# A change to a kernel

A Trainium2 kernel in raw Bass. Each change is traced through the code before it is run; then its result is given, and at the end why.

## The inputs

From the reference program:

~~~python
kernel_name = 'mk_vit_tower_d4_tok_img1024_r4_341d21'
~~~

The reference program's inputs, by name, type and shape:

~~~text
x: float32 [16, 3, 96, 96]
L0_tok_ln1_w: float32 [768]
L0_tok_ln1_b: float32 [768]
L0_tok_lin_w: float32 [768, 256]
L0_tok_lin_b: float32 [256]
L0_tok_ln2_w: float32 [256]
L0_tok_ln2_b: float32 [256]
L0_tok_pos_embedding: float32 [1, 37, 256]
L0_tok_cls_token: float32 [1, 1, 256]
L0_attn_qkv_w: float32 [768, 256]
L0_attn_qkv_b: float32 [768]
L0_attn_proj_w: float32 [256, 256]
L0_attn_proj_b: float32 [256]
L0_attn_rel_pos_emb: float32 [511, 256]
L0_ffn_Ws: float32 [256, 8]
L0_ffn_bs: float32 [8]
L0_ffn_Wg: float32 [8, 256, 688]
L0_ffn_Wu: float32 [8, 256, 688]
L0_ffn_Wd: float32 [8, 688, 256]
L1_attn_Wq: float32 [256, 256]
L1_attn_Wk: float32 [256, 256]
L1_attn_Wv: float32 [256, 256]
L1_attn_Wo: float32 [256, 256]
L1_attn_lq1: float32 [8]
L1_attn_lk1: float32 [8]
L1_attn_lq2: float32 [8]
L1_attn_lk2: float32 [8]
L1_attn_rms_w: float32 [16]
L1_ffn_gate_w: float32 [16, 256]
L1_ffn_expert_bias: float32 [16]
L1_ffn_w1: float32 [16, 256, 256]
L1_ffn_w2: float32 [16, 256, 256]
L1_ffn_w3: float32 [16, 256, 256]
L1_ffn_sw1: float32 [256, 256]
L1_ffn_sw2: float32 [256, 256]
L1_ffn_sw3: float32 [256, 256]
L2_attn_Wq: float32 [256, 1024]
L2_attn_Wk: float32 [256, 1024]
L2_attn_Wv: float32 [256, 1024]
L2_attn_Wo: float32 [1024, 256]
L2_attn_null_k: float32 [1, 16, 1, 64]
L2_attn_null_v: float32 [1, 16, 1, 64]
L2_attn_logit_scale: float32 [16]
L2_ffn_router_weight: float32 [64, 256]
L2_ffn_expert_bias: float32 [64]
L2_ffn_w1: float32 [64, 256, 128]
L2_ffn_w2: float32 [64, 128, 256]
L2_ffn_sw1: float32 [512, 256]
L2_ffn_sw2: float32 [256, 512]
L3_attn_Wq: float32 [256, 256]
L3_attn_Wv: float32 [256, 256]
L3_attn_Wo: float32 [256, 256]
L3_attn_Wg: float32 [256, 256]
L3_attn_beta: float32 [16]
L3_attn_ln_gamma: float32 [256]
L3_attn_ln_beta: float32 [256]
L3_ffn_gate_w: float32 [256, 16]
L3_ffn_gate_b: float32 [16]
L3_ffn_w1: float32 [16, 256, 352]
L3_ffn_b1: float32 [16, 352]
L3_ffn_w3: float32 [16, 256, 352]
L3_ffn_b3: float32 [16, 352]
L3_ffn_w2: float32 [16, 352, 256]
L3_ffn_b2: float32 [16, 256]
L3_ffn_sw1: float32 [256, 704]
L3_ffn_sb1: float32 [704]
L3_ffn_sw3: float32 [256, 704]
L3_ffn_sb3: float32 [704]
L3_ffn_sw2: float32 [704, 256]
L3_ffn_sb2: float32 [256]
~~~

## The kernel

This version passes the check below. Parts that the changes do not touch are left out, as marked.

~~~python
from contextlib import ExitStack
import numpy as np
import concourse.bass as bass
from concourse import mybir
ALU = mybir.AluOpType
ACT = mybir.ActivationFunctionType
AX = mybir.AxisListType
F32 = mybir.dt.float32
F32R = mybir.dt.float32r
BF16 = mybir.dt.bfloat16
P = 128
B, T, D = 16, 37, 256
N = B * T
HN = N // 2
NPAD = 640
TT = NPAD // P
PB = B * (T - 1)
HP = PB // 2
PD = 768
PK = PD // P
KD = D // P
H = 16
OFFSETS = 2 * T - 1
EPS = 1e-5
BANK = 512
MASKED = -1.0e30
SENTINEL = -3.0e38
TAKEN = -2.0e38
LAMBDA_INIT = 0.8 - 0.6 * float(np.exp(-0.3 * 12))
RING = 4
CAPACITY = 2 * ((512 * 6 + 63) // 64)
# ... lines 32 to 34 left out
        self.chunks = H * dv // P
# ... lines 36 to 43 left out
        self.at = sum(len(a.steps) for a in before)
        self.groups_at = sum(a.groups for a in before)
ATT = []
for dv_, keys_, subs_ in ((16, T, 1), (16, T, 2), (64, T + 1, 1)):
    ATT.append(AttentionPlan(dv_, keys_, subs_, list(ATT)))
class ExpertPlan:
    def __init__(self, e, k, f, shared, glu, bias, before):
# ... lines 51 to 56 left out
        self.chunks = self.whole + self.tails
# ... lines 58 to 60 left out
        self.peeled = peeled
        self.segments = [(0, peeled, False)]
        for start, end, final in ((peeled, self.whole, not self.tails), (self.whole, self.chunks, True)):
            looped = max(0, end - start - (1 if final else 0)) // RING * RING
            if looped:
                self.segments.append((start, looped, True))
            if end - start - looped > 0:
                self.segments.append((start + looped, end - start - looped, False))
        self.ungated = [-(-max(0, self.shared_chunks - s) // RING) for s in range(RING)]
        self.up_cols = (4 if glu else 2) * P
# ... lines 71 to 73 left out
        self.at = sum(2 * m.chunks for m in before)
# ... lines 75 to 78 left out
MOE = []
for fields_ in ((8, 2, 688, 0, True, False), (16, 4, 256, 256, True, False),
                (64, 6, 128, 512, False, False), (16, 2, 352, 704, True, True)):
    MOE.append(ExpertPlan(*fields_, list(MOE)))
E_ALL = sum(m.e for m in MOE)
W_MAX = max(m.width for m in MOE)
class NormPlan:
    def __init__(self, n, src, out, after, cols=N, kc=KD, ones="mean_d", w=None, b=None):
        self.n, self.src, self.out, self.after, self.cols = n, src, out, after, cols
        self.kc, self.ones, self.w, self.b = kc, ones, w, b
        self.hc = cols // 2
        self.tiles = [(t, min(P, cols - t * P)) for t in range(TT)]
        self.pieces = [(0, 0, self.hc, 7, 0), (1, self.hc, 3 * P - self.hc, 7, self.hc),
                       (1, 3 * P, cols - 3 * P, 6, P)]
def packed(fields):
    at, out = 0, {}
    for name, width in fields:
        out[name] = (at, width)
        at += width
    return out, at
CONSTS, CONSTS_W = packed([
    ("ident", P), ("mean_d", P), ("mean_pd", P), ("eps", 8), ("head16", 8), ("head64", 2), ("sub", 2), ("shift", 104),
    ("stack37", H), ("stack38", H), ("causal37", T), ("causal38", T + 1)])
VECS, VECS_W = packed([
# ... lines 103 to 105 left out
    ("sb2", 2), ("router_b", E_ALL)])
WEIGHTS_LO, WEIGHTS_LO_W = packed([("lin", PK * D), ("qkv0", KD * 3 * D), ("o0", KD * D),
                                   ("qkv1", KD * 3 * D), ("o1", KD * D)])
WEIGHTS_2, WEIGHTS_2_W = packed([("qkv2", KD * 3 * 1024), ("o2", 8 * D)])
WEIGHTS_3, WEIGHTS_3_W = packed([("qkv3", KD * 3 * D), ("o3", KD * D)])
def vit_tower(nc, ins, out, last_stage=99):
    ctx = ExitStack()
    with ctx:
        sems = {}
        def sem(name):
            if name not in sems:
                sems[name] = ctx.enter_context(nc.semaphore(name))
            return sems[name]
        def sb(name, shape):
            return ctx.enter_context(nc.sbuf_tensor(name, shape, F32))
        def over(name, shape, at):
            return nc.alloc_sbuf_tensor_at(name, shape, F32R, offset=arena_at + at)
        def spread(ap, axis, n):
            ap = ap.unsqueeze(axis)
            shape = list(ap.shape)
            shape[axis] = n
            return ap.broadcast_to(shape)
        ps = ctx.enter_context(nc.psum_tensor("ps", [P, 8, BANK], F32))
        consts = sb("consts", [P, CONSTS_W])
        vecs = sb("vecs", [P, VECS_W])
        weights = sb("weights", [P, max(WEIGHTS_LO_W, WEIGHTS_2_W, WEIGHTS_3_W)])
        router_w = sb("router_w", [P, KD, E_ALL])
        b2 = sb("b2", [H, D])
        h = sb("h", [P, KD, N])
        xn = sb("xn", [P, KD, NPAD])
        arena_at = nc.sbuf_base
        arena = sb("arena", [P, 8 * 2 * B * (T + 1)])
        x_hi, x_lo = (over(n, [P, KD, N], 4 * KD * N * i) for i, n in enumerate(("x_hi", "x_lo")))
        split = {}
        for glu, slots, cols in ((True, 2, 6 * P), (False, 4, 4 * P)):
            split[glu] = [over(f"{n}{slots}", [P, slots, HN], 4 * (2 * KD * N + slots * HN * i))
                          for i, n in enumerate(("hid_hi", "hid_lo"))]
            split[glu] += [over(f"{n}{slots}", [P, RING, cols], 4 * (2 * KD * N + 2 * slots * HN + RING * cols * i))
                           for i, n in enumerate(("w_hi", "w_lo"))]
        q_raw = sb("q_raw", [P, 8 * NPAD])
        v_raw = sb("v_raw", [P, 8 * B * (T + 1)])
        k_ring = sb("k_ring", [P, 2, B * (T + 1)])
        v_stack = sb("v_stack", [P, 4, H * 65])
        scores = sb("scores", [P, 2, H * (T + 1)])
        probs = sb("probs", [P, 2, H * 64])
        row_max = sb("row_max", [P, 2, H])
        probs_t = sb("probs_t", [P, 8 * 2 * T + 27])
        sums_r = sb("sums_r", [P, 2, H])
        att_out = sb("att_out", [P, H * 64])
        att_tmp = sb("att_tmp", [P, H * 16])
        bias0 = sb("bias0", [P, H, T])
        small = sb("small", [P, 96])
        std = sb("std", [P, TT])
        rstd = sb("rstd", [P, TT])
        rms = sb("rms", [P, B // 4 * H])
        act_scratch = sb("act_scratch", [P, 1])
        w_ring = sb("w_ring", [P, RING, W_MAX])
        g_ring = sb("g_ring", [P, RING, N])
        g_tail = sb("g_tail", [P, N])
        router = {n: sb(f"r_{n}", [P, TT, 72]) for n in ("raw", "logit", "hit", "gate")}
        top8 = sb("top8", [P, TT, 8])
        r_small = sb("r_small", [P, 3, TT])
        gates_t = sb("gates_t", [P, NPAD])
        chosen_t = sb("chosen_t", [P, NPAD])
        def const(name):
            at, w = CONSTS[name]
            return consts[:, at:at + w]
        def vec(name, i=0, n=1):
            at = VECS[name][0] + i
            return vecs[:, at:at + n]
        def region(fields, name, k):
            at, w = fields[name]
            return weights[:, at:at + w].rearrange("p (k n) -> p k n", k=k)
        att_w = {0: (region(WEIGHTS_LO, "qkv0", KD), region(WEIGHTS_LO, "o0", KD)),
                 1: (region(WEIGHTS_LO, "qkv1", KD), region(WEIGHTS_LO, "o1", KD)),
                 2: (region(WEIGHTS_2, "qkv2", KD), region(WEIGHTS_2, "o2", 8)),
# ... lines 182 to 201 left out
        def v_view(a):
            return v_raw[:, 0:a.chunks * B * a.keys].rearrange("p (m b s) -> p m b s", m=a.chunks, b=B)
        def k_view(a, slot):
            return k_ring[:, slot, 0:B * a.keys].rearrange("p (b s) -> p b s", b=B)
        def kblk_view(a):
            return arena[:, 0:H * B * a.keys].rearrange("p (m j b s) -> p m j b s", m=a.chunks, j=a.hpc, b=B)
        v_raw_free = v_raw[:, 2 * B * (T + 1):]
        def stack_view(a, slot):
            return v_stack[:, slot, 0:H * (a.dv + 1)].rearrange("p (h d) -> p h d", h=H)
        def stack_parts(a, p, r, odd):
            S, slot = a.keys, 2 * (p % 2)
            rows = slice(64 * odd, 64 * odd + S)
            if a.chunks == 2:
                src = ps[0:S, 4, :].rearrange("p (i h e d) -> p i h e d", i=2, e=2, d=a.dv)[:, :, :, odd, :]
                dst = v_stack[:, slot:slot + 2, 0:H * (a.dv + 1)].rearrange("p i (h e d) -> p i h e d", e=2, d=a.dv + 1)
                return src, dst[rows, :, :, odd, 0:a.dv]
            img, half = divmod(r, 2)
            src = ps[0:S, 4, :].rearrange("p (h e d) -> p h e d", e=2, d=a.dv)[:, :, odd, :]
            dst = stack_view(a, slot + img).rearrange("p (h e) d -> p h e d", e=2)
            return src, dst[rows, 4 * half:4 * half + 4, odd, 0:a.dv]
        def out_view(l, p):
            if l == 1:
                return g_ring[:, :, :].rearrange("p r n -> p (r n)")[:, p * D:(p + 1) * D]
            return att_out[:, 0:ATT[l].chunks * P]
        out_bank = {0: 7, 1: 6, 2: 2}
        def value_banks(l, s):
            return 5 + s % 2 if l == 0 else 5
        def stack_mask(a):
            return const("stack37" if a.keys == T else "stack38")
        gate_rows = {l: nc.dram_tensor(f"gate_rows{l}", [m.whole + H, N], F32, kind="Internal").ap()
                     for l, m in enumerate(MOE)}
        def chunk_walk(eng, m, body):
            for first, count, looped in m.segments:
                if looped:
                    with eng.Fori(0, count // RING) as i:
                        for j in range(RING):
                            body(i * RING + (first + j), first + j, i)
                else:
                    for c in range(first, first + count):
                        body(c, c, 0)
        norms = [NormPlan("patch", patches, None, ("patches_in1", 16), PB, PK, "mean_pd"),
                 NormPlan("embed", embed, None, ("embed_done", 4), PB)]
        for l in range(4):
            norms.append(NormPlan(f"att{l}", h, xn, ("h_embed", 1) if l == 0 else (f"h_moe{l - 1}", 4)))
            if l == 3:
                norms.append(NormPlan("ema", mixed, normed3, ("mixed", 1), w="gamma", b="ln_beta"))
            norms.append(NormPlan(f"moe{l}", h, xn, (f"h_att{l}", 4)))
        for at, s in enumerate(norms):
# ... lines 250 to 256 left out
        def _(sp):
# ... lines 258 to 268 left out
            for l, m in enumerate(MOE):
# ... lines 270 to 272 left out
                def load_weights(c, place, i):
                    slot = place % RING
                    sp.dma_start(w_ring[:, slot, 0:m.width], w_in[c]).then_inc(sem(f"w_in{slot}"), 16)
                def load_gate(c, place, i):
                    if place < m.whole:
                        slot = place % RING
                        row = gate_rows[l][bass.ds(c, 1), :].broadcast_to([P, N])
                        sp.dma_start(g_ring[:, slot, :], row).then_inc(sem(f"gate_in{slot}"), 16)
# ... lines 281 to 284 left out
                def load_next(c, place, i):
                    sp.wait_ge(sem("down_done"), m.at + i * (2 * RING) + 2 * (place - RING) + 2)
                    load_weights(c, place, i)
# ... lines 288 to 296 left out
                def stream(c, place, i):
                    if place >= max(RING, m.shared_chunks):
                        load_next(c, place, i)
                        load_gate(c, place, i)
                    if m.tails and place == m.peeled - 1:
                        for e in range(m.e):
                            r = m.tail_rows
                            row = gate_rows[l][m.shared_chunks + e:m.shared_chunks + e + 1, :].broadcast_to([r, N])
                            sp.dma_start(g_tail[e * r:(e + 1) * r, :], row).then_inc(sem(f"tail_in{l}"), 16)
# ... lines 306 to 316 left out
        def _(pe):
            def keep_busy(bank, n):
                busy = consts[:, 0:2 * P].bitcast(BF16)
                for _ in range(n):
                    pe.matmul(ps[:, bank, 0:BANK], busy[:, 0:P], busy, start=True, stop=True)
            def norm(s, filler=True):
                means(s)
                if filler:
                    keep_busy(3, 6)
                variances(s, filler)
            def means(s):
                for t in range(2):
                    pe.wait_ge(sem(s.after[0]), s.after[1] if s.src is not h else max(1, s.after[1] * (t + 1) // 2))
                    for k in range(s.kc):
                        mm = pe.matmul(ps[:, 4 + t, 0:s.hc], const(s.ones), s.src[:, k, t * s.hc:(t + 1) * s.hc],
                                       start=(k == 0), stop=(k == s.kc - 1))
                    mm.then_inc(sem("mean"), 1)
            def variances(s, filler=False):
                for t, rows in s.tiles:
                    if t in (0, 2):
# ... lines 337 to 344 left out
                for t, rows in s.tiles:
                    bank, col = (7, t * P) if t < 3 else (6, (t - 2) * P)
                    mm = pe.matmul(ps[:, bank, col:col + rows], rstd[0:rows, t:t + 1].broadcast_to([rows, P]),
                                   ident[0:rows, 0:rows], start=True, stop=True)
                    if t in (2, TT - 1):
                        mm.then_inc(sem("rstd_spread"), 1)
            def project(l, w, chunks):
                pe.wait_ge(sem(f"att_w{0 if l == 1 else l}"), 16)
                pe.wait_ge(sem(f"normed_att{l}"), 2)
                j = 0
                for m in range(3 * chunks):
                    for t in range(2):
                        if j >= 8:
                            pe.wait_ge(sem(f"proj_out{l}_{j % 2}"), (j - 8) // 2 + 1)
                        for k in range(KD):
                            mm = pe.matmul(ps[:, j % 8, 0:HN], w[:, k, m * P:(m + 1) * P],
                                           xn[:, k, t * HN:(t + 1) * HN], start=(k == 0), stop=(k == KD - 1))
                        mm.then_inc(sem(f"proj{l}"), 1)
                        j += 1
            def attention(l):
                a = ATT[l]
                w_qkv, w_o = att_w[l]
                project(l, w_qkv, a.chunks)
                kb, vv, S = kblk_view(a), v_view(a), a.keys
                pe.wait_ge(sem("q_pad"), l + 1)
                for par in range(2):
                    pe.wait_ge(sem(f"proj_out{l}_{par}"), 3 * a.chunks)
                keep_busy(2, 10 if l < 2 else 1)
                pe.wait_ge(sem(f"kblk_chunk_v{l}"), a.chunks)
                pe.wait_ge(sem(f"kblk_chunk_s{l}"), a.chunks)
                def score(s):
                    p, i = a.steps[s]
# ... lines 377 to 388 left out
                def stack(p, r):
                    if p * a.rounds + r >= 1:
                        pe.wait_ge(sem(f"stacked_even{l}"), p * a.rounds + r)
                        pe.wait_ge(sem(f"stacked_odd{l}"), p * a.rounds + r)
                    for n in range(4):
                        img, m = divmod(4 * r + n, a.chunks)
                        mm = pe.transpose(ps[0:S, 4, n * P:(n + 1) * P], vv[:, m, 2 * p + img, :], ident)
                    mm.then_inc(sem(f"stack{l}"), 1)
                def turn_out(g):
                    if l == 1:
                        pe.wait_ge(sem("rms_normed"), g + 1)
                    else:
                        pe.wait_ge(sem("summed"), a.at + g + 1)
                    if g:
                        pe.wait_ge(sem("out_copied"), a.groups_at + g)
                    for n in range(a.group):
                        for m in range(a.chunks):
                            dst = ps[:, out_bank[l] + n // 2 + m // 4, (2 * n % 4 + m % 4) * P:(2 * n % 4 + m % 4 + 1) * P]
                            mm = pe.transpose(dst, out_view(l, g * a.group + n)[:, m * P:(m + 1) * P], ident)
                    mm.then_inc(sem("turned"), 1)
                def turn_probs(s):
                    p, i = a.steps[s]
                    pe.wait_ge(sem("exped"), a.at + s + 1)
                    if s >= 1:
                        pe.wait_ge(sem("probs_copied"), a.at + s)
                    if l == 2 and s >= 2:
                        pe.wait_ge(sem("out_copied"), a.groups_at + s - 1)
                    for g in range(8):
                        mm = pe.transpose(ps[:, 2 + g // 4, (g % 4) * P:(g % 4 + 1) * P],
                                          probs[:, s % 2, g * P:(g + 1) * P], ident)
                    mm.then_inc(sem("probs_turned"), 1)
# ... lines 420 to 470 left out
            def output(l, w_o, chunks, src, after):
                pe.wait_ge(sem(after[0]), after[1])
                for t in range(2):
                    for m in range(KD):
                        for k in range(chunks):
                            mm = pe.matmul(ps[:, 4 + 2 * m + t, 0:HN], w_o[:, k, m * P:(m + 1) * P],
                                           src[:, k, t * HN:(t + 1) * HN], start=(k == 0), stop=(k == chunks - 1))
                        mm.then_inc(sem("out_proj"), 1)
            def route(l):
                m = MOE[l]
                pe.wait_ge(sem(f"normed_moe{l}"), 2)
                if l == 0:
                    pe.wait_ge(sem("router_w_in"), 32)
                for t in range(TT):
                    for k in range(KD):
                        mm = pe.matmul(ps[:, 0, t * m.e:(t + 1) * m.e], xn[:, k, t * P:(t + 1) * P],
                                       router_w[:, k, m.col:m.col + m.e], start=(k == 0), stop=(k == KD - 1))
                mm.then_inc(sem("logits"), 1)
            def turn_gates(l):
                m = MOE[l]
                pe.wait_ge(sem("gated"), l + 1)
                for n, src in enumerate([router["gate"], router["hit"]][:2 if l == 2 else 1]):
                    for t in range(TT):
                        mm = pe.transpose(ps[0:m.e, 2 * n + t // 4, (t % 4) * P:(t % 4 + 1) * P],
                                          src[:, t, 0:m.e], ident)
                mm.then_inc(sem("gates_turned"), 1)
# ... lines 497 to 500 left out
                def bank_of(place, t):
                    return 4 + 2 * t if m.glu else 4 + 2 * (place % 2) + t
                def split_product(dst, w_at, slot, xh, xl, first, last, **kw):
                    wh, wl = w_hi[:, slot, w_at:w_at + P], w_lo[:, slot, w_at:w_at + P]
                    pe.matmul(dst, wh, xh, start=first, stop=False, **kw)
                    pe.matmul(dst, wh, xl, start=False, stop=False, **kw)
                    return pe.matmul(dst, wl, xh, start=False, stop=last, **kw)
# ... lines 508 to 526 left out
                def down(place, i, t):
                    slot = place % RING
                    hid = (2 * place + t) % m.slots
                    if 2 * place + t == 0:
                        pe.wait_ge(sem("gates_ready"), l + 1)
                    pe.wait_ge(sem("hid_lo_done"), m.at + i * (2 * RING) + 2 * place + t + 1)
                    for d in range(KD):
                        mm = split_product(ps[:, 2 * d + t, 0:HN], m.up_cols + d * P, slot, hid_hi[:, hid, :],
                                           hid_lo[:, hid, :], place == 0,
                                           2 * place + t >= total - 2 and not m.bias, skip_group_check=True)
                    mm.then_inc(sem("down_done"), 1)
                def down_of(place, t, i):
                    u = 2 * place + t - m.lag
                    if u >= 0:
                        down(u // 2, i, u % 2)
                def body(c, place, i):
                    for t in range(2):
                        up(place, i, t)
                        if 2 * place + t == m.lag - 1:
                            turn_gates(l)
                        down_of(place, t, i)
# ... lines 548 to 592 left out
            for l in range(4):
# ... lines 594 to 598 left out
                else:
                    project(3, att_w[3][0], KD)
                    norm(norm_of["ema"], filler=False)
                    output(3, att_w[3][1], KD, mixed, ("ema_gated", 1))
                if last_stage < 2 * l + 2:
                    break
# ... lines 605 to 608 left out
        def _(act):
            loaded = [0]
            def load_table(func):
                if loaded[0]:
                    act.wait_ge(sem("table_loaded"), loaded[0])
                loaded[0] += 1
                act.activation(act_scratch[:, :], ident[:, 0:1], func).then_inc(sem("table_loaded"), 1)
            def norm(s, after=None):
                load_table(ACT.Sqrt)
                squares(s)
                deviations(s)
                if after is not None:
                    load_table(after)
            def squares(s):
                for t in range(2):
                    act.wait_ge(sem("centred"), s.at + t + 1)
                    cols = slice(t * s.hc, (t + 1) * s.hc)
                    act.activation(s.sq[:, :, cols], s.cen[:, :, cols], ACT.Square).then_inc(sem("square"), 1)
            def deviations(s):
                act.wait_ge(sem("var"), s.index + 1)
                rows = s.tiles[-1][1]
                act.activation(std[:, 0:TT - 1], ps[:, 6, 0:TT - 1], ACT.Sqrt, bias=eps_col)
                act.activation(std[0:rows, TT - 1:TT], ps[0:rows, 6, TT - 1:TT], ACT.Sqrt,
                               bias=eps_col[0:rows]).then_inc(sem("std"), 1)
            def from_proj(l, j):
                act.wait_ge(sem(f"proj{l}"), j + 1)
            def attention(l):
                a = ATT[l]
                S = a.keys
                if l == 0:
                    act.wait_ge(sem("q_bias_scaled"), 1)
                for j in range(0, 6 * a.chunks, 2):
                    kind, m = divmod(j // 2, a.chunks)
                    from_proj(l, j)
                    src = ps[:, j % 8, 0:HN]
                    imgs = src.rearrange("p (b s) -> p b s", b=B // 2)
                    done = sem(f"proj_out{l}_0")
                    if kind == 0 and l == 0:
                        act.activation(q_all[:, m, 0:HN], src, ACT.Identity, bias=small[:, m:m + 1],
                                       scale=0.25).then_inc(done, 1)
                    elif kind == 0 and l == 1:
                        if m == 0:
                            act.wait_ge(sem("sub_scaled"), 1)
                        act.activation(q_all[:, m, 0:HN], src, ACT.Identity, scale=small[:, 8:9])
                        act.activation(q_all[:, 2 + m, 0:HN], src, ACT.Identity, scale=small[:, 9:10]).then_inc(done, 1)
                    elif kind == 0:
                        if m == 0:
                            act.wait_ge(sem("logit_scale_ready"), 1)
                        act.activation(q_all[:, m, 0:HN], src, ACT.Identity, scale=small[:, 24 + m:25 + m]).then_inc(done, 1)
                    elif kind == 1:
                        if m >= 2:
                            act.wait_ge(sem(f"kblk_chunk_v{l}"), m - 1)
                            act.wait_ge(sem(f"kblk_chunk_s{l}"), m - 1)
                        bias = vec("k_b", m) if l == 0 else 0.0
                        act.activation(k_view(a, m % 2)[:, 0:B // 2, 0:T], imgs, ACT.Identity, bias=bias).then_inc(done, 1)
                    else:
                        bias = vec("v_b", m) if l == 0 else 0.0
                        act.activation(v_view(a)[:, m, 0:B // 2, 0:T], imgs, ACT.Identity, bias=bias).then_inc(done, 1)
                    if kind == 1:
                        act.wait_ge(sem(f"k_chunk{l}"), m + 1)
                        act.wait_ge(sem(f"proj_out{l}_0"), a.chunks + m + 1)
                        hm = const("head16" if a.dv == 16 else "head64")
                        heads = range(1, a.hpc, 3)
                        for jh in heads:
                            ins_ = act.activation(kblk_view(a)[:, m, jh], k_view(a, m % 2), ACT.Copy, scale=hm[:, jh:jh + 1])
                        ins_.then_inc(sem(f"kblk_chunk_s{l}"), 1)
                def stack_even(p, rounds):
                    for r in rounds:
                        act.wait_ge(sem(f"stack{l}"), p * a.rounds + r + 1)
                        if p >= 2:
                            act.wait_ge(sem("valued"), a.at + (p - 1) * a.subs)
                        src, dst = stack_parts(a, p, r, 0)
                        act.activation(dst, src, ACT.Copy).then_inc(sem(f"stacked_even{l}"), 1)
                def exponentials(s):
                    act.wait_ge(sem("shifted"), a.at + s + 1)
                    if s >= 2:
                        act.wait_ge(sem("probs_turned"), a.at + s - 1)
                    act.activation(probs[:, s % 2, :].rearrange("p (h k) -> p h k", h=H)[:, :, 0:S],
                                   scores[:, s % 2, 0:H * S].rearrange("p (h s) -> p h s", h=H),
                                   ACT.Exp).then_inc(sem("exped"), 1)
                act.wait_ge(sem("stack_ones"), l + 1)
                stack_even(0, range(a.rounds))
                exponentials(0)
                for s, (p, i) in enumerate(a.steps):
                    stacks = s + 1 < len(a.steps) and a.steps[s + 1][1] == 0
                    if s + 1 < len(a.steps):
                        exponentials(s + 1)
# ... lines 696 to 701 left out
                    src = ps[:, 2:4, :].rearrange("p b (g i t) -> p (b g) i t", g=4, i=2)
                    act.activation(pt, src[:, :, :, 0:T], ACT.Copy).then_inc(sem("probs_copied"), 1)
                    if l == 1 and s - 1 in a.turn_at:
                        root_mean_square(a.turn_at.index(s - 1))
                    if stacks:
# ... lines 707 to 715 left out
            def root_mean_square(g):
                act.wait_ge(sem("mean_square"), g + 1)
                act.activation(rms[:, :], rms[:, :], ACT.Sqrt).then_inc(sem("rms_ready"), 1)
            def copy_out(l, a, g):
                act.wait_ge(sem("turned"), a.groups_at + g + 1)
                for n in range(a.group):
                    p = g * a.group + n
                    bank = out_bank[l] + n // 2
                    src = ps[:, bank:bank + a.chunks // 4 + 1, :].rearrange("p b (m i t) -> p (b m) i t", m=4, i=2)
                    at = 2 * n % 4
                    src = src[:, at:at + a.chunks, :, 0:T]
                    dst = q_all[:, 0:a.chunks, 2 * p * T:2 * (p + 1) * T].rearrange("p m (i t) -> p m i t", i=2)
                    ins_ = act.activation(dst, src, ACT.Copy, scale=small[:, 10:11] if l == 1 else 1.0)
                ins_.then_inc(sem("out_copied"), 1)
            def route(l):
                m = MOE[l]
                if l == 2:
                    act.wait_ge(sem("logits"), l + 1)
                    src = ps[:, 0, 0:TT * m.e].rearrange("p (t e) -> p t e", t=TT)
                    act.activation(router["raw"][:, :, 0:m.e], src, ACT.Sigmoid).then_inc(sem("sigmoid2"), 1)
                else:
                    act.wait_ge(sem(f"raw_shifted{l}"), 1)
                    act.activation(router["gate"][:, :, 0:m.e], router["gate"][:, :, 0:m.e], ACT.Exp).then_inc(sem(f"raw_exp{l}"), 1)
            def split_weights(l, place, i):
                m = MOE[l]
                w_hi = split[m.glu][2]
                slot = place % RING
                act.wait_ge(sem(f"w_in{slot}"), i * 16 + 16 * (place // RING + 1 + m.weights_at[slot]))
                if place >= RING:
                    act.wait_ge(sem("down_done"), m.at + i * (2 * RING) + 2 * (place - RING) + 2)
                act.activation(w_hi[:, slot, 0:m.split_cols], w_ring[:, slot, 0:m.split_cols],
                               ACT.Copy).then_inc(sem("w_hi_done"), 1)
            def experts(l):
                m = MOE[l]
                func = ACT.Silu if m.glu else ACT.Gelu_apprx_tanh
                hid_hi = split[m.glu][0]
                def high_part(i, u):
                    unit = m.at + i * (2 * RING) + u
                    act.wait_ge(sem("hidden_done"), unit + 1)
                    if u >= m.slots:
                        act.wait_ge(sem("down_done"), unit - m.slots + 1)
                    act.activation(hid_hi[:, u % m.slots, :], hidden[:, u % 2, :], ACT.Copy).then_inc(sem("hid_hi_done"), 1)
                def body(c, place, i):
                    for t in range(2):
# ... lines 760 to 783 left out
            for n, (t, at, width, bank, col) in enumerate(s.pieces):
                act.wait_ge(sem("rstd_spread"), t + 1)
                act.activation(rstd_rows[:, at:at + width], ps[:, bank, col:col + width], ACT.Copy).then_inc(sem("rstd_out"), 1)
            for n in range(2 * KD):
                t, m = divmod(n, KD)
# ... lines 789 to 797 left out
            for l in range(4):
# ... lines 799 to 803 left out
                else:
                    for j in range(0, 12, 2):
# ... lines 806 to 808 left out
                        act.activation(dst[:, m, 0:HN], ps[:, j % 8, 0:HN],
                                       ACT.Silu if kind == 2 else ACT.Copy).then_inc(sem("proj_out3_0"), 1)
                    for m in range(KD):
                        j = 9 + 2 * m
# ... lines 813 to 818 left out
                for t in range(2):
                    cols = slice(t * HN, (t + 1) * HN)
                    act.wait_ge(sem(f"normed_moe{l}"), t + 1)
                    act.activation(x_hi[:, :, cols], xn[:, :, cols], ACT.Copy).then_inc(sem("x_hi_done"), 1)
                split_weights(l, 0, 0)
                route(l)
# ... lines 825 to 827 left out
        def _(pool):
            pool.memset(xn[:, :, N:NPAD], 0.0).then_inc(sem("xn_pad"), 1)
            pool.memset(probs_t[:, :], 1.0).then_inc(sem("probs_t_pad"), 1)
            pool.memset(att_out[:, :], 0.0).then_inc(sem("att_out_pad"), 1)
            for l in range(4):
# ... lines 833 to 840 left out
                for s in range(len(a.steps) if a else 0):
                    S = a.keys
                    pool.wait_ge(sem("maxed"), a.at + s + 1)
                    sc = scores[:, s % 2, 0:H * S].rearrange("p (h s) -> p h s", h=H)
                    pool.tensor_tensor(sc, sc, spread(row_max[:, s % 2, :], 2, S), ALU.subtract).then_inc(sem("shifted"), 1)
        @block.vector
        def _(dve):
            chain = [0]
            def link(ins_):
                chain[0] += 1
                ins_.then_inc(sem("vector_chain"), 1)
                dve.wait_ge(sem("vector_chain"), chain[0])
            def centre(s):
                dve.wait_ge(sem(s.after[0]), s.after[1])
                for t in range(2):
                    cols = slice(t * s.hc, (t + 1) * s.hc)
                    dve.wait_ge(sem("mean"), s.at + t + 1)
                    dve.tensor_tensor(s.cen[:, :, cols], s.src[:, :, cols], spread(ps[:, 4 + t, 0:s.hc], 1, s.kc),
                                      ALU.subtract).then_inc(sem("centred"), 1)
            def reciprocals(s):
                rows = s.tiles[-1][1]
                dve.wait_ge(sem("std"), s.index + 1)
                dve.reciprocal(rstd[:, 0:TT - 1], std[:, 0:TT - 1])
                dve.reciprocal(rstd[0:rows, TT - 1:TT], std[0:rows, TT - 1:TT]).then_inc(sem("rstd_ready"), 1)
            def norm(s, done):
# ... lines 866 to 868 left out
                for t, at, width, bank, col in s.pieces:
                    cols = slice(at, at + width)
                    dve.wait_ge(sem("rstd_spread"), s.at + t + 1)
                    ins_ = dve.tensor_tensor(s.out[:, :, cols], s.cen[:, :, cols],
                                             spread(ps[:, bank, col:col + width], 1, s.kc), ALU.mult)
                    if s.w:
                        link(ins_)
                        for k in range(s.kc):
                            ins_ = dve.tensor_scalar(s.out[:, k, cols], s.out[:, k, cols], vec(s.w, k), vec(s.b, k),
                                                     ALU.mult, ALU.add)
                    if at != s.hc:
                        ins_.then_inc(sem(done), 1)
            def attention(l):
                a = ATT[l]
                S = a.keys
                dve.wait_ge(sem(f"normed_att{l}"), 2)
                dve.memset(q_all[:, 0:a.subs * a.chunks, N:NPAD], 0.0).then_inc(sem("q_pad"), 1)
                dve.wait_ge(sem("att_zeroed"), 2 * l + 2)
                ones = v_stack[:, :, 0:H * (a.dv + 1)].rearrange("p i (h d) -> p i h d", h=H)[:, :, :, a.dv]
                dve.tensor_copy(ones, spread(stack_mask(a), 1, 4)).then_inc(sem("stack_ones"), 1)
                if l == 2:
                    for slot in range(2):
                        link(dve.memset(k_ring[:, slot, :], 0.0))
                    for m in range(a.chunks):
                        link(dve.tensor_copy(v_view(a)[:, m, :, T:S], spread(vec("null_v", m), 1, B)))
                    link(dve.tensor_scalar(small[:, 24:32], small[:, 32:40], 0.125, None, ALU.mult))
                    dve.tensor_copy(small[:, 92:93], small[:, 24:25]).then_inc(sem("logit_scale_ready"), 1)
                for j in range(1, 6 * a.chunks, 2):
                    kind, m = divmod(j // 2, a.chunks)
                    dve.wait_ge(sem(f"proj{l}"), j + 1)
                    src = ps[:, j % 8, 0:HN]
                    imgs = src.rearrange("p (b s) -> p b s", b=B // 2)
                    done = sem(f"proj_out{l}_1")
                    if kind == 0 and l == 0:
                        dve.tensor_scalar(q_all[:, m, HN:N], src, vec("q_b", m), 0.25, ALU.add, ALU.mult).then_inc(done, 1)
                    elif kind == 0 and l == 1:
                        for i in range(2):
                            ins_ = dve.tensor_scalar(q_all[:, 2 * i + m, HN:N], src, small[:, 8 + i:9 + i], None, ALU.mult)
                        ins_.then_inc(done, 1)
                    elif kind == 0:
                        dve.tensor_scalar(q_all[:, m, HN:N], src, small[:, 24 + m:25 + m], None, ALU.mult).then_inc(done, 1)
                    elif kind == 1:
                        if m >= 2:
                            dve.wait_ge(sem(f"kblk_chunk_v{l}"), m - 1)
                            dve.wait_ge(sem(f"kblk_chunk_s{l}"), m - 1)
# ... lines 914 to 924 left out
                        for jh in range(a.hpc):
                            if jh % 3 != 1:
                                ins_ = dve.tensor_scalar(kblk_view(a)[:, m, jh], k_view(a, m % 2), hm[:, jh:jh + 1], None, ALU.mult)
                                if first:
                                    ins_.then_inc(sem(f"k_chunk{l}"), 1)
                                    first = False
                                    last_ins = None
                                else:
                                    last_ins = ins_
                        if last_ins is not None:
                            last_ins.then_inc(sem(f"kblk_chunk_v{l}"), 1)
                        else:
# ... lines 937 to 958 left out
                def stack_odd(p, rounds):
                    for r in rounds:
                        dve.wait_ge(sem(f"stacked_even{l}"), p * a.rounds + r + 1)
                        if p >= 2:
                            dve.wait_ge(sem("valued"), a.at + (p - 1) * a.subs)
                        src, dst = stack_parts(a, p, r, 1)
                        dve.tensor_copy(dst, src).then_inc(sem(f"stacked_odd{l}"), 1)
                def summed(s):
                    p, i = a.steps[s]
                    d1 = a.dv + 1
                    dve.wait_ge(sem("valued"), a.at + s + 1)
                    if l != 1 and s >= 1:
                        dve.wait_ge(sem("turned"), a.groups_at + s)
                    if l == 2:
                        parts = [(ps[:, 5 + b, 0:n * d1].rearrange("p (h d) -> p h d", h=n), 6 * b, n)
                                 for b, n in enumerate((6, 6, 4))]
                    else:
                        parts = [(ps[:, value_banks(l, s), 0:H * d1].rearrange("p (h d) -> p h d", h=H), 0, H)]
# ... lines 977 to 990 left out
                def group_view(g):
                    return g_ring[:, :, :].rearrange("p r n -> p (r n)")[:, g * a.group * D:(g + 1) * a.group * D]
                def mean_square(g):
                    o = group_view(g)
                    sq = v_raw_free[:, 0:a.group * D]
                    link(dve.tensor_tensor(sq, o, o, ALU.mult))
                    link(dve.tensor_reduce(rms[:, :], sq.rearrange("p (h d) -> p h d", d=a.dv), AX.X, ALU.add))
                    dve.tensor_scalar(rms[:, :], rms[:, :], 1.0 / a.dv, EPS, ALU.mult, ALU.add).then_inc(sem("mean_square"), 1)
                def rms_norm(g):
                    o = group_view(g).rearrange("p (h d) -> p h d", d=a.dv)
                    dve.wait_ge(sem("rms_ready"), g + 1)
                    link(dve.reciprocal(rms[:, :], rms[:, :]))
                    dve.tensor_tensor(o, o, spread(rms[:, :], 2, a.dv), ALU.mult).then_inc(sem("rms_normed"), 1)
# ... lines 1004 to 1022 left out
            def residual(l, bias):
                for t in range(2):
                    for m in range(KD):
                        cols = slice(t * HN, (t + 1) * HN)
                        dve.wait_ge(sem("out_proj"), 4 * l + 2 * t + m + 1)
                        src = ps[:, 4 + 2 * m + t, 0:HN]
                        if bias:
                            ins_ = dve.scalar_tensor_tensor(h[:, m, cols], src, vec(bias, m), h[:, m, cols], ALU.add, ALU.add)
                        else:
                            ins_ = dve.tensor_tensor(h[:, m, cols], src, h[:, m, cols], ALU.add)
                        ins_.then_inc(sem(f"h_att{l}"), 1)
# ... lines 1034 to 1053 left out
            def route(l):
                m = MOE[l]
                E, K = m.e, m.k
# ... lines 1057 to 1072 left out
                else:
                    link(dve.tensor_tensor(raw[:, :, 0:E], src, bias, ALU.add))
                    link(dve.tensor_reduce(r_small[:, 0, :], raw[:, :, 0:E], AX.X, ALU.max))
                    dve.tensor_tensor(gate[:, :, 0:E], raw[:, :, 0:E], spread(r_small[:, 0, :], 2, E),
                                      ALU.subtract).then_inc(sem("raw_shifted3"), 1)
                    dve.wait_ge(sem("raw_exp3"), 1)
                    link(dve.tensor_reduce(r_small[:, 1, :], gate[:, :, 0:E], AX.X, ALU.add))
# ... lines 1080 to 1091 left out
                if l in (0, 1):
# ... lines 1093 to 1095 left out
                    dve.tensor_tensor(gate[:, :, 0:E], gate[:, :, 0:E], spread(r_small[:, 0, :], 2, E),
                                      ALU.subtract).then_inc(sem(f"raw_shifted{l}"), 1)
                    dve.wait_ge(sem(f"raw_exp{l}"), 1)
                elif l == 2:
# ... lines 1100 to 1109 left out
            def spread_gates(l):
                E = MOE[l].e
                dve.wait_ge(sem("gates_turned"), l + 1)
                turned = lambda first: ps[0:E, first:first + 2, :].rearrange("p b n -> p (b n)")[:, 0:NPAD]
                if l != 2:
                    dve.tensor_copy(gates_t[0:E, 0:NPAD], turned(0)).then_inc(sem("gates_ready"), 1)
                else:
                    link(dve.tensor_copy(chosen_t[0:E, 0:NPAD], turned(2)))
                    link(dve.tensor_tensor_scan(g_tail[0:E, 0:N], chosen_t[0:E, 0:N], gates_t[0:E, 0:N], 0.0, ALU.add, ALU.add))
                    dve.scalar_tensor_tensor(gates_t[0:E, 0:N], g_tail[0:E, 0:N], float(CAPACITY), turned(0)[:, 0:N],
                                             ALU.is_le, ALU.mult).then_inc(sem("gates_ready"), 1)
            def split_weights(l, place, i):
                m = MOE[l]
                w_hi, w_lo = split[m.glu][2:]
                slot = place % RING
                dve.wait_ge(sem("w_hi_done"), m.chunks_at + i * RING + place + 1)
                dve.tensor_tensor(w_lo[:, slot, 0:m.split_cols], w_ring[:, slot, 0:m.split_cols],
                                  w_hi[:, slot, 0:m.split_cols].bitcast(F32), ALU.subtract).then_inc(sem("w_lo_done"), 1)
            def experts(l):
                m = MOE[l]
                hid_hi, hid_lo = split[m.glu][:2]
                def low_part(i, u):
                    dve.wait_ge(sem("hid_hi_done"), m.at + i * (2 * RING) + u + 1)
                    dve.tensor_tensor(hid_lo[:, u % m.slots, :], hidden[:, u % 2, :], hid_hi[:, u % m.slots, :].bitcast(F32),
                                      ALU.subtract).then_inc(sem("hid_lo_done"), 1)
                def body(c, place, i):
                    slot = place % RING
# ... lines 1137 to 1260 left out
            for l in range(4):
# ... lines 1262 to 1272 left out
                for t in range(2):
                    cols = slice(t * HN, (t + 1) * HN)
                    dve.wait_ge(sem("x_hi_done"), 2 * l + t + 1)
                    dve.tensor_tensor(x_lo[:, :, cols], xn[:, :, cols], x_hi[:, :, cols].bitcast(F32),
                                      ALU.subtract).then_inc(sem("x_split"), 1)
                split_weights(l, 0, 0)
                route(l)
                experts(l)
def lay_out(x):
    f = {k: np.asarray(v) for k, v in x.items()}
    def cols(v):
        return v.reshape(-1, P).T
    def rows(w):
        return w.reshape(-1, P, w.shape[1]).transpose(1, 0, 2).reshape(P, -1)
# ... lines 1287 to 1291 left out
    def put(arr, fields, name, val):
        at, w = fields[name]
        arr[:, at:at + w] = np.asarray(val).reshape(-1, w)
# ... lines 1295 to 1319 left out
    put(v, VECS, "lambdas", np.tile(lam, (P, 1)))
    put(v, VECS, "rms_w", np.tile(f["L1_attn_rms_w"], 8)[:, None])
# ... lines 1322 to 1326 left out
    put(v, VECS, "router_b", np.tile(np.concatenate(biases), (P, 1)))
# ... lines 1328 to 1352 left out
    def pack(l, ups, down, biases=()):
        m = MOE[l]
        cols_ = []
        for routed, shared in ups:
            r = chunk_rows(m, routed, shared)
            cols_.append(r.reshape(-1, P, KD, P).transpose(0, 3, 2, 1).reshape(-1, P, KD * P))
        cols_.append(chunk_rows(m, *down))
        for routed, shared in biases:
            cols_.append(chunk_rows(m, routed[:, :, None], None if shared is None else shared[:, None]))
        return np.concatenate(cols_, 2)
# ... lines 1363 to 1371 left out
def kernel(**inputs):
    import concourse.bacc as _bacc
    from concourse.bass_utils import run_bass_kernel_spmd as _run
    nc = _bacc.Bacc("TRN2", target_bir_lowering=False, num_devices=1)
    arrays = {f"in_{k}": a for k, a in lay_out(inputs).items()}
    ins = {k[3:]: nc.dram_tensor(k, a.shape, mybir.dt.from_np(a.dtype), kind="ExternalInput").ap()
           for k, a in arrays.items()}
    out = nc.dram_tensor("out_tokens", (P, KD, N), F32, kind="ExternalOutput").ap()
    vit_tower(nc, ins, out)
    r = _run(nc, [arrays], core_ids=[0])
    got = r.results[0]["out_tokens"]
    return np.ascontiguousarray(got.transpose(2, 1, 0).reshape(B, T, D))
~~~

## The check

Each version is built for the chip and then run in the instruction-level simulator with its race detector on. The run must end, and the outputs must be finite and agree with the reference within bounds. A version can fail by a data race, a semaphore race, a deadlock, NaN or inf, wrong values, a read of memory that it has not written, or a refusal by the build. The simulator fills memory that was never written with NaN and refuses most reads of bytes that still belong to an earlier tile.

## Change 1, to the kernel above

~~~diff
--- before.py
+++ after.py
@@ -118,8 +118,8 @@
             return sems[name]
         def sb(name, shape):
             return ctx.enter_context(nc.sbuf_tensor(name, shape, F32))
-        def over(name, shape, at):
-            return nc.alloc_sbuf_tensor_at(name, shape, F32R, offset=arena_at + at)
+        def over(name, shape, at, base=None):
+            return nc.alloc_sbuf_tensor_at(name, shape, F32R, offset=(arena_at if base is None else base) + at)
         def spread(ap, axis, n):
             ap = ap.unsqueeze(axis)
             shape = list(ap.shape)
@@ -146,6 +146,7 @@
         v_raw = sb("v_raw", [P, 8 * B * (T + 1)])
         k_ring = sb("k_ring", [P, 2, B * (T + 1)])
         v_stack = sb("v_stack", [P, 4, H * 65])
+        scores_at = nc.sbuf_base
         scores = sb("scores", [P, 2, H * (T + 1)])
         probs = sb("probs", [P, 2, H * 64])
         row_max = sb("row_max", [P, 2, H])
@@ -160,7 +161,11 @@
         rms = sb("rms", [P, B // 4 * H])
         act_scratch = sb("act_scratch", [P, 1])
         w_ring = sb("w_ring", [P, RING, W_MAX])
+        g_ring_at = nc.sbuf_base
         g_ring = sb("g_ring", [P, RING, N])
+        x2_hi, x2_lo = (over(n, [P, KD, N], 4 * KD * N * i, g_ring_at) for i, n in enumerate(("x2_hi", "x2_lo")))
+        w2_hi, w2_lo = (over(n, [P, 2, KD * P], 4 * 2 * KD * P * i, scores_at)
+                        for i, n in enumerate(("w2_hi", "w2_lo")))
         g_tail = sb("g_tail", [P, N])
         router = {n: sb(f"r_{n}", [P, TT, 72]) for n in ("raw", "logit", "hit", "gate")}
         top8 = sb("top8", [P, TT, 8])
@@ -357,8 +362,19 @@
                         if j >= 8:
                             pe.wait_ge(sem(f"proj_out{l}_{j % 2}"), (j - 8) // 2 + 1)
                         for k in range(KD):
+                            cols = slice(t * HN, (t + 1) * HN)
+                            if l == 2:
+                                if t == k == 0:
+                                    pe.wait_ge(sem("w2_lo_done"), m + 1)
+                                if m == k == 0:
+                                    pe.wait_ge(sem("x2_lo_done"), t + 1)
+                                wh, wl = (a_[:, m % 2, k * P:(k + 1) * P] for a_ in (w2_hi, w2_lo))
+                                pe.matmul(ps[:, j % 8, 0:HN], wh, x2_hi[:, k, cols], start=(k == 0), stop=False)
+                                pe.matmul(ps[:, j % 8, 0:HN], wh, x2_lo[:, k, cols], start=False, stop=False)
+                                mm = pe.matmul(ps[:, j % 8, 0:HN], wl, x2_hi[:, k, cols], start=False, stop=(k == KD - 1))
+                                continue
                             mm = pe.matmul(ps[:, j % 8, 0:HN], w[:, k, m * P:(m + 1) * P],
-                                           xn[:, k, t * HN:(t + 1) * HN], start=(k == 0), stop=(k == KD - 1))
+                                           xn[:, k, cols], start=(k == 0), stop=(k == KD - 1))
                         mm.then_inc(sem(f"proj{l}"), 1)
                         j += 1
             def attention(l):
@@ -637,6 +653,20 @@
                 S = a.keys
                 if l == 0:
                     act.wait_ge(sem("q_bias_scaled"), 1)
+                def high_weights(m):
+                    if m == 0:
+                        act.wait_ge(sem("att_w2"), 16)
+                    if m >= 2:
+                        act.wait_ge(sem("proj2"), 2 * (m - 1))
+                    act.activation(w2_hi[:, m % 2, :].rearrange("p (k n) -> p k n", k=KD),
+                                   att_w[2][0][:, :, m * P:(m + 1) * P], ACT.Copy).then_inc(sem("w2_hi_done"), 1)
+                if l == 2:
+                    high_weights(0)
+                    high_weights(1)
+                    for t in range(2):
+                        cols = slice(t * HN, (t + 1) * HN)
+                        act.wait_ge(sem("normed_att2"), t + 1)
+                        act.activation(x2_hi[:, :, cols], xn[:, :, cols], ACT.Copy).then_inc(sem("x2_hi_done"), 1)
                 for j in range(0, 6 * a.chunks, 2):
                     kind, m = divmod(j // 2, a.chunks)
                     from_proj(l, j)
@@ -672,6 +702,8 @@
                         for jh in heads:
                             ins_ = act.activation(kblk_view(a)[:, m, jh], k_view(a, m % 2), ACT.Copy, scale=hm[:, jh:jh + 1])
                         ins_.then_inc(sem(f"kblk_chunk_s{l}"), 1)
+                    if l == 2 and 1 <= j // 2 < 3 * a.chunks - 1:
+                        high_weights(j // 2 + 1)
                 def stack_even(p, rounds):
                     for r in rounds:
                         act.wait_ge(sem(f"stack{l}"), p * a.rounds + r + 1)
@@ -881,6 +913,20 @@
             def attention(l):
                 a = ATT[l]
                 S = a.keys
+                def low_weights(m):
+                    dve.wait_ge(sem("w2_hi_done"), m + 1)
+                    dve.tensor_tensor(w2_lo[:, m % 2, :].rearrange("p (k n) -> p k n", k=KD),
+                                      att_w[2][0][:, :, m * P:(m + 1) * P],
+                                      w2_hi[:, m % 2, :].bitcast(F32).rearrange("p (k n) -> p k n", k=KD),
+                                      ALU.subtract).then_inc(sem("w2_lo_done"), 1)
+                if l == 2:
+                    low_weights(0)
+                    for t in range(2):
+                        cols = slice(t * HN, (t + 1) * HN)
+                        dve.wait_ge(sem("x2_hi_done"), t + 1)
+                        dve.tensor_tensor(x2_lo[:, :, cols], xn[:, :, cols], x2_hi[:, :, cols].bitcast(F32),
+                                          ALU.subtract).then_inc(sem("x2_lo_done"), 1)
+                    low_weights(1)
                 dve.wait_ge(sem(f"normed_att{l}"), 2)
                 dve.memset(q_all[:, 0:a.subs * a.chunks, N:NPAD], 0.0).then_inc(sem("q_pad"), 1)
                 dve.wait_ge(sem("att_zeroed"), 2 * l + 2)
@@ -895,6 +941,8 @@
                     dve.tensor_copy(small[:, 92:93], small[:, 24:25]).then_inc(sem("logit_scale_ready"), 1)
                 for j in range(1, 6 * a.chunks, 2):
                     kind, m = divmod(j // 2, a.chunks)
+                    if l == 2 and 1 <= j // 2 < 3 * a.chunks - 1:
+                        low_weights(j // 2 + 1)
                     dve.wait_ge(sem(f"proj{l}"), j + 1)
                     src = ps[:, j % 8, 0:HN]
                     imgs = src.rearrange("p (b s) -> p b s", b=B // 2)
~~~

### Trace

1. Hunks in order.
 - `over` gains a `base` argument.
 - `scores_at` and `g_ring_at` record `nc.sbuf_base` before `scores` and `g_ring`. x2_hi/x2_lo [P,2,592] lie over g_ring, and w2_hi/w2_lo [P,2,256] over scores.
 - `project`, for l == 2, waits on w2_lo_done and x2_lo_done and issues three F32R matmuls per k into bank j % 8.
 - ScalarE attention adds `high_weights` (att_w2, proj2, w2_hi_done) and the x2_hi copies (normed_att2, x2_hi_done), plus a call at the end of each loop trip.
 - VectorE attention adds `low_weights` (w2_hi_done, w2_lo_done) and the x2_lo subtracts, plus a call at the top of each loop trip.

2. Overlay sizes. x2: 2 × 2 × 592 = 2368 floats, and g_ring is 4 × 592 = 2368 floats, an exact fit. w2: 2 × 512 = 1024 floats, and scores is 2 × 16 × 38 = 1216 floats. No new space is allocated beyond existing tensors. If the base were rounded up for g_ring, x2 would start a few bytes earlier, in the last bytes of w_ring slot 3. Layer 2's chunk width (64-expert plan, no bias) is 512 floats by up_cols 256 plus 256, less than the 768 of a glu plan, so those last bytes are not in use then.

3. Operand legality. The new outputs are F32R views written by ScalarE Copy and by VectorE subtract, as in x_hi and x_lo. The moving width is 296 columns, and the output of 296 fp32 is within one 512-float bank. Each VectorE subtract has two SBUF inputs, both starting at partition 0, so the Trainium skill's VectorE page on inputs starting in different quadrants gives no concern. The accumulation flags are start at k == 0 on the first product and stop on the third product of k == 1, one group per bank, which closes.

4. Does anything still use g_ring when x2_hi is written? ScalarE waits `normed_att2 >= t+1`. That norm follows h_moe1, and so follows the layer-1 gate reads. The next gate loads for layer 2 need gates made after attention 2. The bodies that place `s.cen` and `s.sq` are left out; nothing printed puts them over g_ring or scores.

5. Does anything still use scores when w2_hi slot 0 is written? The layer-1 scores are consumed by ScalarE's exponentials, and ScalarE's `centred` wait in the att2 norm, which follows h_moe1, comes after the layer-1 work. The layer-2 score writes follow PE's score matmuls, which come after `project` in PE order; the TensorE page states that matmuls complete in program order. Closed.

6. First trips of the weight ring. ScalarE does high 0 and high 1 (w2_hi_done = 2), then x2_hi for both halves. VectorE does low 0, x2_lo for both halves and low 1 (w2_lo_done = 2). PE m = 0 needs w2_lo_done 1 and x2_lo_done 1 then 2, so proj2 reaches 2. PE m = 1 needs w2_lo_done 2, so proj2 reaches 4. ScalarE at j = 2 runs `high_weights(2)`, which waits proj2 >= 2, so slot 0 has been read by PE. VectorE's read of w2_hi slot 0 came before PE's m = 0 through w2_lo_done. VectorE at j = 3 runs `low_weights(2)`, waiting w2_hi_done >= 3. The write to w2_lo slot 0 is ordered through ScalarE's proj2 wait. Reuse is sound.

7. Last trips. The calls cover j // 2 = 1..22, that is m = 2..23, and `3 * a.chunks` is 24, so every m that PE waits for has a producer in the text. Whether the producers are reachable in order is a separate question.

8. Q trips, j // 2 = 2..7 (kind 0). ScalarE at trip i waits proj2 >= 2i + 1, writes q_all, then calls high(i+1). VectorE at the top of trip i waits w2_hi_done >= i + 2, which ScalarE supplies without needing anything from VectorE's trip i. At trip 0, `logit_scale_ready` comes from VectorE before its loop. After trip 7, w2_hi_done = 9 and w2_lo_done = 9, and PE can run m = 8 (j = 16, 17).

9. First K trip, j // 2 = 8, kind 1, m = 0. ScalarE at j = 16 waits proj2 >= 17, writes k_view, then meets `act.wait_ge(sem(f"k_chunk{l}"), m + 1)`, i.e. k_chunk2 >= 1. Its call `high_weights(9)` stands after this whole block. The question is who raises k_chunk2.

10. The printed increment is in VectorE's loop: `ins_.then_inc(sem(f"k_chunk{l}"), 1)`, on the first `tensor_scalar` into kblk_view for the current m. With hpc = 16/8 = 2, jh = 0 satisfies `jh % 3 != 1` and carries it. It is issued within VectorE's trip j = 17, in the same j // 2 = 8. The lines 914 to 924 just before it are left out, but they lie later in the trip than its top.

11. At the top of that same VectorE trip stands `low_weights(9)`, whose first line is `dve.wait_ge(sem("w2_hi_done"), m + 1)`, i.e. w2_hi_done >= 10. The count is 9: highs 0 and 1 before the loop plus highs 2..8 from trips 1..7. The tenth increment is `high_weights(9)`, which ScalarE issues only after its k_chunk2 wait.

12. Could another path break the ring? VectorE cannot pass its wait to issue the kblk product of m = 0, because waits on one engine's stream are in order. Nor can VectorE have raised k_chunk2 in an earlier trip, since trips 0..7 are kind 0. k_chunk2 carries the layer number, so layers 0 and 1 add nothing to it. ScalarE cannot issue high(9) earlier. PE finishes m = 8 and then waits w2_lo_done >= 10, which VectorE owes. Thus ScalarE waits for VectorE, VectorE waits for ScalarE and PE waits for VectorE, on any timing.

13. Remaining places. att_w2 is awaited by ScalarE at 16, the same count as in project; VectorE's reads of weights follow through w2_hi_done. Replacing the xn slice by `cols` changes nothing for the other layers. Each new semaphore has a single incrementing engine.

14. Weighing. The overlays, ring reuse, flags and operand rules close on the printed lines. The cycle at the first K chunk of layer 2 is met on every schedule, before any output leaves, and no earlier race is visible. The forecast is a deadlock: ScalarE stops at k_chunk2 >= 1, VectorE at w2_hi_done >= 10.

Verdict before the run: it deadlocks (chance of passing: 3 in 100).

### Result

The version deadlocked.

~~~text
DeadlockException: Deadlock detected!
simulate(): machine quiescent with 40 timeline(s) still parked — deadlock:
  core 0 I-270: parked on SemWait { wait: SyncWait { sync_type: semaphore, id: 112, ant_name: Some("gates_ready"), wait_mode: sem_ge_imm, wait_value: Some(3), wait_reg: None }, receive_overhead_ns: 0 }
  core 0 I-3145: parked on SemWait { wait: SyncWait { sync_type: semaphore, id: 190, ant_name: Some("w2_lo_done"), wait_mode: sem_ge_imm, wait_value: Some(10), wait_reg: None }, receive_overhead_ns: 29 }
  core 0 I-6521: parked on SemWait { wait: SyncWait { sync_type: semaphore, id: 238, ant_name: Some("k_chunk2"), wait_mode: sem_ge_imm, wait_value: Some(1), wait_reg: None }, receive_overhead_ns: 4 }
  core 0 I-7523: parked on SemWait { wait: SyncWait { sync_type: semaphore, id: 247, ant_name: Some("maxed"), wait_mode: sem_ge_imm, wait_value: Some(25), wait_reg: None }, receive_overhead_ns: 35 }
~~~

## Trying a fix

Steps 9 to 12 found this cycle: `k_chunk2` at 1 and `w2_lo_done` at 10 are its parked waits; `gates_ready` 3 and `maxed` 25 are later layer-2 work. ScalarE must issue `high_weights` before its `k_chunk` wait, where proj2 >= j + 1 already covers slot reuse.

~~~diff
--- before.py
+++ after.py
@@ -695,4 +695,6 @@
                         bias = vec("v_b", m) if l == 0 else 0.0
                         act.activation(v_view(a)[:, m, 0:B // 2, 0:T], imgs, ACT.Identity, bias=bias).then_inc(done, 1)
+                    if l == 2 and 1 <= j // 2 < 3 * a.chunks - 1:
+                        high_weights(j // 2 + 1)
                     if kind == 1:
                         act.wait_ge(sem(f"k_chunk{l}"), m + 1)
@@ -703,6 +705,4 @@
                             ins_ = act.activation(kblk_view(a)[:, m, jh], k_view(a, m % 2), ACT.Copy, scale=hm[:, jh:jh + 1])
                         ins_.then_inc(sem(f"kblk_chunk_s{l}"), 1)
-                    if l == 2 and 1 <= j // 2 < 3 * a.chunks - 1:
-                        high_weights(j // 2 + 1)
                 def stack_even(p, rounds):
                     for r in rounds:
~~~

In trip i, `high_weights(i + 1)` waits for proj2 >= 2i, below the 2i + 1 already met, so w2_hi_done reaches i + 2 before ScalarE needs VectorE's same trip. The earlier K-slot waits concern chunk m - 2, whose trip has its weights. Counts, slots and space stay the same. The left-out placement of `s.cen`, `s.sq` and `rstd_rows` could still expose an overlap with g_ring or scores, but a pass is likelier. Chance of passing: 87 in 100.

The patched version passed the check.

The run confirms that the deadlock is gone and that no second fault shows in the simulator; the patched version was not run on a chip. The patch cures the fault and keeps the three-product split. It gives up only that ScalarE's kblk copies now queue behind the next high copy. "`w2_lo_done` at 10" is not one of "its parked waits": PE hangs off the cycle. The cycle's other wait, VectorE's on `w2_hi_done` at 10, is not among the four printed lines of 40; it is read from the code, and the patch bears it out. "Must" is too strong: `low_weights` could instead follow the first kblk product.

## Why change 1 failed

The deciding rule is that each engine runs its own stream and that a wait holds everything after it in that stream. It comes from the code and the Trainium skill's architecture page.

The original kernel has the same `k_chunk` wait. There VectorE's trip never needed a later ScalarE instruction.

The skill's hang page lists unsatisfiable waits as a cause, so a chip would hang too (not run).

The trace in hindsight. The forecast was right, and steps 9 to 12 decided it. One aside in step 2 is wrong: `g_ring_at` is read after `w_ring` is allocated, so even if `g_ring` were rounded up, x2 could not start in the last bytes of `w_ring` slot 3. Nothing in the forecast turned on it.

Step 10 takes the position of the increment with lines 914 to 924 left out; the message confirms that `k_chunk2` stayed below 1. Step 4 rests partly on left-out lines for `s.cen`, `s.sq` and the first gate loads; the park on `gates_ready` at 3 fits its claim that layer 2's gate loads come later. Steps 2 to 6 concern what lies before the stall, and the patched version keeps those overlays and operands and passes.

To carry over. When a change adds a producer and consumer pair to two engines' existing loops, place each call against the waits already in the same trip. A producer call after a wait on the other engine, met by a consumer wait before that engine's signal, is a cycle.
